# A change to a kernel

A Trainium2 kernel in raw Bass. Each change is traced through the code before it is run; then its result is given, and at the end why.

## The inputs

The reference program's inputs, by name, type and shape:

~~~text
x: float32 [2, 1024, 256]
ctx_1024: float32 [2, 64, 256]
g_xattn: float32 [1]
g_ffn: float32 [1]
L0_xattn_Wq: float32 [256, 16, 64]
L0_xattn_bq: float32 [16, 64]
L0_xattn_Wk: float32 [256, 16, 64]
L0_xattn_bk: float32 [16, 64]
L0_xattn_Wv: float32 [256, 16, 64]
L0_xattn_bv: float32 [16, 64]
L0_xattn_Wo: float32 [16, 64, 256]
L0_xattn_bo: float32 [256]
L0_ffn_W_gate_router: float32 [256, 8]
L0_ffn_expert_bias: float32 [8]
L0_ffn_Wg: float32 [8, 256, 192]
L0_ffn_Wu: float32 [8, 256, 192]
L0_ffn_Wd: float32 [8, 192, 256]
L0_ffn_Wg_s: float32 [256, 192]
L0_ffn_Wu_s: float32 [256, 192]
L0_ffn_Wd_s: float32 [192, 256]
~~~

## The kernel

This version passes the check below. Parts that the changes do not touch are left out, as marked.

~~~python
from contextlib import ExitStack
import concourse.bass as bass
from concourse import mybir
F32 = mybir.dt.float32
F32R = mybir.dt.float32r
I32 = mybir.dt.int32
U32 = mybir.dt.uint32
ALU = mybir.AluOpType
ACT = mybir.ActivationFunctionType
AX_X = mybir.AxisListType.X
P = 128
B, SEQ, D = 2, 1024, 256
KV = 64
H, DH = 16, 64
HP = H // 2
HK = H * KV
KC = D // P
E, F = 8, 192
FH = F // 2
FA = P
FB = F - FA
TOKENS = B * SEQ
T = TOKENS // P
TB = SEQ // P
TOPK = 2
SLOT_TILES = (TOKENS * TOPK + E * (P - 1)) // P
Q = SLOT_TILES + 1
RING = 4
TURNS = 2
ROW = D + 4
REGION = T
PAD_TILE = E * REGION
BATCHES = [(0, 3), (3, 6), (6, 9), (9, 12), (12, 14), (14, 15), (15, 16)]
# ... lines 34 to 40 stand in the diff
FAR = 8192.0
BIG = 3.0e38
def flamingo_layer(nc, x, ctx_kv, g_xattn, g_ffn, Wq, bq, Wk, bk, Wv, bv, Wo, bo,
                   W_router, expert_bias, Wg, Wu, Wd, Wg_s, Wu_s, Wd_s, out):
    stack = ExitStack()
    with stack:
        def sb(name, shape, dt=F32):
            return stack.enter_context(nc.sbuf_tensor(name, shape, dt))
        def sem(name):
            return stack.enter_context(nc.semaphore(name))
        x_sb = sb("x_sb", [P, T, D])
        folded = ExitStack()
        AB_hi, AB_lo = [folded.enter_context(nc.sbuf_tensor(name, [P, B, 2, KC * HK], F32R)) for name in ("AB_hi", "AB_lo")]
        folded.close()
        AB_free = sb("AB_free", [P, 2, B, 2 * KC * HK])
        plane = [AB_free[:, k, 1, :].rearrange("p (t d) -> p t d", d=D) for k in range(TOPK)]
        late_out = plane[1]
        A_hi, A_lo = [AB[:, :, 0, :].rearrange("p b (k n) -> p b k n", k=KC) for AB in (AB_hi, AB_lo)]
        B_hi, B_lo = [AB[:, :, 1, :].rearrange("p b (c d) -> p b c d", d=D) for AB in (AB_hi, AB_lo)]
        q_sum = sb("q_sum", [P, HP])
        q_beta = sb("q_beta", [P, HP])
        Wsh_hi = sb("Wsh_hi", [P, KC, 2 * F + E], F32R)
        Wsh_lo = sb("Wsh_lo", [P, KC, 2 * F + E], F32R)
# ... lines 64 to 110 left out
        ones_r = sb("ones_r", [P, P], F32R)
        before = sb("before", [P, E, E])
# ... lines 113 to 120 left out
        mask = sb("mask", [P, T, E], F32R)
# ... lines 122 to 125 left out
        weight = sb("weight", [P, T, TOPK])
# ... lines 127 to 131 left out
        tile_e = sb("tile_e", [P, Q])
        tile_gap = sb("tile_gap", [1, Q, E])
# ... lines 134 to 144 stand in the diff
        xg = [probs[:, RING * D + k * ROW:RING * D + (k + 1) * ROW] for k in range(RING - 1)]
        xg.append(pT_hi[:, :, :].rearrange("p c s -> p (c s)")[:, 0:ROW].bitcast(F32))
        fold = ExitStack()
        def fb(name, shape, dt=F32):
            return fold.enter_context(nc.sbuf_tensor(name, shape, dt))
        Wk_sb = fb("Wk_sb", [P, KC, H * DH])
        Wq_sb = fb("Wq_sb", [P, KC, H * DH])
        Wv_sb = fb("Wv_sb", [P, KC, H * DH])
        Wo_sb = fb("Wo_sb", [P, HP, D])
# ... lines 154 to 157 left out
        bias_cols = fb("bias_cols", [P, 3 * HP])
        vT = fb("vT", [P, HP, B, P])
        raw_sh = fb("raw_sh", [P, KC, 2 * F + E])
# ... lines 161 to 169 left out
        bank = [stack.enter_context(nc.psum_tensor(f"bank{i}", [P, 512], F32)) for i in range(2, 8)]
        scores_ps = stack.enter_context(nc.psum_tensor("scores_ps", [P, HK], F32))
        pT_ps = bank[0:2]
        att_ps, xT_ps, h_ps, hy_ps = bank[2], bank[3], bank[4], bank[5]
        route = bank[5]
# ... lines 175 to 181 stand in the diff
        late_ps = [[scores_ps[:, 0:512], scores_ps[:, 512:1024], att_ps][z % 3] if z < NB else sum_ps[z - NB] for z in range(T)]
        diag = [late_hid[:, n, 0:P] for n in range(2 * (T - NB))]
        gT_ps = [bank[3], bank[2]]
        eh_ps = [bank[4], scores_ps[:, 0:512]]
        ehT_ps = [bank[5], scores_ps[:, 512:1024]]
        ey_ps = [bank[0], bank[1]]
        rows_dram = nc.dram_tensor("rows_dram", [(PAD_TILE + 1) * P, ROW], F32, kind="Internal").ap()
        routed_dram = nc.dram_tensor("routed_dram", [TOPK * TOKENS, D], F32, kind="Internal").ap()
        ld_ctx = sem("ld_ctx")
        ld_k = [sem(f"ld_k{g}") for g in range(2)]
# ... lines 192 to 197 stand in the diff
        ld_sh = sem("ld_sh")
        ld_d = [sem("ld_d0"), sem("ld_d1")]
# ... lines 200 to 220 left out
        scattered = [sem(f"scattered{k}") for k in range(RING)]
# ... lines 222 to 227 left out
        ehT_done = sem("ehT_done")
        ehT_hi_done = sem("ehT_hi_done")
# ... lines 230 to 236 stand in the diff
        diag_done = sem("diag_done")
        tail_summed = sem("tail_summed")
        tail_copied = sem("tail_copied")
        chunk_turns_done = sem("chunk_turns_done")
        plane0_added = sem("plane0_added")
        plane1_added = sem("plane1_added")
        late_read = sem("late_read")
        const_step = sem("const_step")
        const_half = sem("const_half")
# ... lines 246 to 248 left out
        kv_ps = sem("kv_ps")
        kv_done = sem("kv_done")
# ... lines 251 to 258 left out
        B_hi_done = sem("B_hi_done")
        B_done = sem("B_done")
        wsh_hi_done = sem("wsh_hi_done")
        wsh_done = sem("wsh_done")
# ... lines 263 to 296 left out
        late_added = sem("late_added")
# ... lines 298 to 300 left out
        out_stored = sem("out_stored")
# ... lines 302 to 308 stand in the diff
                step(t, t % 2)
        def expert_loop(eng, step):
            turns = (SLOT_TILES - 5 - 2 * RING) // (TURNS * RING)
# ... lines 312 to 330 left out
        def after(eng, s, n):
            if not isinstance(n, int) or n > 0:
                eng.wait_ge(s, n)
        def store(eng, c):
            b, t = c // (TB // 2), 2 * c % TB
            eng.dma_start(out[b, t * P:(t + 2) * P, :].rearrange("(t p) d -> p t d", p=P),
                          x_sb[:, 2 * c:2 * c + 2, :]).then_inc(out_stored, 16)
        def load_plane(eng, k, t, n, loaded):
            rows = routed_dram[t * TOPK * P:(t + n) * TOPK * P, :].rearrange("(t p k) d -> p t k d", p=P, k=TOPK)
            eng.dma_start(plane[k][:, t:t + n, :], rows[:, :, k, :]).then_inc(loaded, 16)
# ... lines 341 to 352 left out
        def _(sp):
            def load_heads(W_sb, W, g, loaded):
                sp.dma_start(W_sb[:, :, g * GC * P:(g + 1) * GC * P],
                             W[:, g * H // NG:(g + 1) * H // NG, :].rearrange("(k p) h f -> p k (h f)", p=P)).then_inc(loaded[g], 16)
            load_heads(Wq_sb, Wq, 0, ld_q)
            sp.dma_start(ctx_sb[:, :], ctx_kv.rearrange("b s d -> (b s) d")).then_inc(ld_ctx, 16)
            for j, b_in in enumerate((bq, bk, bv)):
                sp.dma_start(bias_rows[j * HP:(j + 1) * HP, :],
                             b_in.rearrange("(c p) f -> c (p f)", p=2)).then_inc(ld_ctx, 16)
            load_heads(Wq_sb, Wq, 1, ld_q)
# ... lines 363 to 380 stand in the diff
            sp.wait_ge(wsh_hi_done, 2)
            for e in range(E):
                q = e % 2
                after(sp, w_lo_done, e - 1)
# ... lines 385 to 389 left out
            for n in range(4):
# ... lines 391 to 397 left out
                                 Wd[2 * n:2 * n + 2, FA:F, :].rearrange("e p d -> p e d")).then_inc(ld_d[n % 2], 16)
# ... lines 399 to 404 stand in the diff
            sp.wait_ge(pads_put, 16)
            def expert_step(j, k, i):
                n = j + RING
                if k % RING == 0 and in_tiles(n):
                    sp.load(src_regs, tile_src[0:1, bass.ds(n, RING)])
                    sources[:] = [sp.snap(r, min_val=0, max_val=PAD_TILE * P) for r in src_regs]
# ... lines 411 to 433 stand in the diff
                sp.wait_ge(scattered[r], 16 * len(range(r, SLOT_TILES, RING)))
            sp.wait_ge(out_stored, 16 * (T // 2))
        @block.gpsimd
        def _(pool):
# ... lines 438 to 441 left out
            nc.gpsimd.memset(half_row[:, :], 0.5).then_inc(const_half, 1)
# ... lines 443 to 472 left out
            def norm_factors(b):
                ts = slice(*NORMS[b])
                pool.wait_ge(mv1_done, NORMS[b][1])
                nc.gpsimd.tensor_scalar(ve1[:, ts], mv1[:, ts, 1], LN_EPS, None, ALU.add).then_inc(ln1_step, 1)
                pool.wait_ge(ln1_step, 4 * b + 1)
                nc.gpsimd.tensor_tensor(rstd1[:, ts], ve1[:, ts], minus_half[:, ts], ALU.pow).then_inc(ln1_step, 1)
                pool.wait_ge(ln1_step, 4 * b + 2)
                nc.gpsimd.tensor_tensor(shift1[:, ts], mv1[:, ts, 0], rstd1[:, ts], ALU.mult).then_inc(ln1_step, 1)
                pool.wait_ge(ln1_step, 4 * b + 3)
                nc.gpsimd.tensor_scalar(shift1[:, ts], shift1[:, ts], -1.0, 1.0, ALU.mult, ALU.add).then_inc(ln1_step, 1)
                pool.wait_ge(ln1_step, 4 * b + 4)
            norm_factors(0)
# ... lines 485 to 492 stand in the diff
                if t >= FIRST:
# ... lines 494 to 503 left out
            def second_norm(w):
                pool.wait_ge(mv2_done, w + 1)
                after(pool, xn2_done, w)
                nc.gpsimd.tensor_tensor(ve2[:, :], mv2[:, 1:2], eps_col[:, :], ALU.add).then_inc(ln2_step, 1)
                nc.gpsimd.tensor_tensor(neg_mean2[:, :], mv2[:, 0:1], minus_one[:, :], ALU.mult).then_inc(ln2_step, 1)
                pool.wait_ge(ln2_step, 4 * w + 1)
                nc.gpsimd.tensor_tensor(rstd2[:, :], ve2[:, :], minus_half[:, 0:1], ALU.pow).then_inc(ln2_step, 1)
                pool.wait_ge(ln2_step, 4 * w + 3)
                nc.gpsimd.tensor_tensor(shift2[:, :], neg_mean2[:, :], rstd2[:, :], ALU.mult).then_inc(ln2_step, 1)
            def step(t, q):
# ... lines 514 to 523 left out
                if inside(m):
                    pool.wait_ge(inv_done, m + 1)
# ... lines 526 to 531 stand in the diff
                    nc.gpsimd.tensor_tensor(W_lo[:, KC * e:KC * (e + 1), :], raw_w[q],
                                            W_hi[:, KC * e:KC * (e + 1), :].bitcast(F32), ALU.subtract).then_inc(w_lo_done, 1)
                if 2 + E <= t < 4 + E:
                    n = t - 2 - E
                    part = slice(4 * n, 4 * n + 4)
                    pool.wait_ge(wd_hi_done, n + 1)
                    nc.gpsimd.tensor_tensor(Wd_lo[:, part, :], raw_d[n % 2][:, :, :, :].rearrange("p e k d -> p (e k) d"),
                                            Wd_hi[:, part, :].bitcast(F32), ALU.subtract).then_inc(wd_lo_done, 1)
# ... lines 540 to 563 left out
        def _(act):
            def norm_x(n):
                for b, (a, _) in enumerate(NORMS):
                    if n == a:
                        act.wait_ge(ln1_step, 4 * b + 4)
                after(act, xT_done, n - 1)
                nc.scalar.activation(xn[n % 2][:, :], x_sb[:, n, :], ACT.Identity,
                                     scale=rstd1[:, n:n + 1], bias=shift1[:, n:n + 1]).then_inc(xn_done, 1)
# ... lines 572 to 584 left out
            act.wait_ge(ld_misc, 64)
# ... lines 586 to 588 left out
            act.wait_ge(gates_done, 2)
# ... lines 590 to 596 stand in the diff
                nc.scalar.activation(Wsh_hi[:, :, :], raw_sh[:, :, :], ACT.Copy).then_inc(wsh_hi_done, 1)
                nc.scalar.activation(Wds[:, :, :], raw_ds[:, :, :], ACT.Copy, scale=half_tgf[0:FH, 0:1]).then_inc(wsh_hi_done, 1)
            def round_upper():
                act.wait_ge(const_route, 10)
                nc.scalar.activation(upper[:, :], upper_f, ACT.Copy).then_inc(upper_done, 1)
            def high_x(u):
                act.wait_ge(xT_done, u + 1)
# ... lines 604 to 609 stand in the diff
            def high_p(t):
                for h in range(2):
                    act.wait_ge(pT_done, 2 * t + h + 1)
                    if h == 0:
                        after(act, att_done, t)
                    nc.scalar.activation(pT_hi[:, 4 * h:4 * h + 4, :],
                                         pT_ps[h][:, :].rearrange("p (c s) -> p c s", c=4),
                                         ACT.Copy).then_inc(pT_hi_done, 1)
# ... lines 618 to 623 left out
            def second_norm(w):
                act.wait_ge(ln2_step, 4 * w + 4)
                after(act, rows_put[w % KEEP], 16 * TOPK * (w // KEEP))
                nc.scalar.activation(xn2[:, w % KEEP, D + TOPK:D + TOPK + 1], pair_row[:, w:w + 1], ACT.Copy)
                nc.scalar.activation(xn2[:, w % KEEP, 0:D], x_sb[:, w, :], ACT.Identity,
                                     scale=rstd2[:, 0:1], bias=shift2[:, 0:1]).then_inc(xn2_done, 1)
# ... lines 630 to 639 left out
            def step(t, q):
# ... lines 641 to 661 left out
                if 2 + E <= t < 6 + E:
                    n = t - 2 - E
                    act.wait_ge(ld_d[n % 2], 48 * (n // 2 + 1))
                    act.wait_ge(att_done, TB)
# ... lines 666 to 682 stand in the diff
                nc.scalar.activation(late_out[:, z, :], late_ps[z][:, 0:D], ACT.Copy).then_inc(late_read, 1)
            gates_of_shared(T - 2)
            second_norm(T - 1)
# ... lines 686 to 695 left out
            def expert_step(j, k, i):
# ... lines 697 to 721 left out
                n = j - (SLOT_TILES - 2 * (T - NB) + 1) if isinstance(j, int) else -1
                if 0 <= n < 2 * (T - NB):
                    if n == 0:
                        act.wait_ge(weights_done, 1)
                        act.wait_ge(const_step, 5)
# ... lines 727 to 732 stand in the diff
                if z % 2:
                    act.wait_ge(tail_copied, z - NB + 1)
                    store(act, z // 2)
        @block.vector
        def _(dve):
            dve.wait_ge(ctxT_ps, 1)
            nc.vector.tensor_copy(ctxT[:, :, :], bank[0][:, 0:KC * P].rearrange("p (k s) -> p k s", k=KC)).then_inc(ctxT_done, 1)
            nc.vector.tensor_scalar(bias_cols[:, 0:HP], bank[0][:, 256:256 + HP], DH ** -0.5 / D, None, ALU.mult).then_inc(ctxT_done, 1)
            nc.vector.tensor_copy(bias_cols[:, HP:3 * HP], bank[0][:, 256 + HP:256 + 3 * HP]).then_inc(ctxT_done, 1)
            dve.wait_ge(ctxT_done, 3)
            for j in range(HP // 2):
                dve.wait_ge(wqT_ps, j + 1)
                nc.vector.tensor_reduce(q_sum[:, 2 * j:2 * j + 2], bank[j][:, :].rearrange("p (c d) -> p c d", c=2),
                                        AX_X, ALU.add).then_inc(q_sum_done, 1)
                dve.wait_ge(q_sum_done, j + 1)
                nc.vector.scalar_tensor_tensor(out=q_beta[:, 2 * j:2 * j + 2], in0=q_sum[:, 2 * j:2 * j + 2],
                                               scalar=-DH ** -0.5 / D, in1=bias_cols[:, 2 * j:2 * j + 2],
                                               op0=ALU.mult, op1=ALU.add).then_inc(q_beta_done, 1)
            dve.wait_ge(zeroed, 2)
            for g in range(NG):
                dve.wait_ge(kv_ps, g + 1)
                for p in range(2):
                    rows = slice(64 * p, 64 * p + 64)
# ... lines 756 to 798 stand in the diff
                steps[0] += 1
                ins.then_inc(route_step, 1)
                dve.wait_ge(route_step, steps[0])
# ... lines 802 to 846 left out
            def tables():
# ... lines 848 to 861 left out
                chain(nc.vector.tensor_tensor(tile_off[:, :], tile_off[:, :], iota_q[0:1, :], ALU.add))
                nc.vector.tensor_scalar(tile_src[:, :], tile_off[:, :], float(PAD_TILE), float(P), ALU.min,
                                        ALU.mult).then_inc(tile_src_done, 1)
                chain(nc.vector.tensor_reduce(tile_e[:, :], cmp_ps, AX_X, ALU.add))
                chain(nc.vector.tensor_scalar(tile_e[:, :], tile_e[:, :], float(E - 1), None, ALU.min))
# ... lines 867 to 876 stand in the diff
                                               op0=ALU.add, op1=ALU.mult).then_inc(gact_done, 1)
                dve.wait_ge(gact_done, v + 1)
                nc.vector.tensor_tensor(late_hid[:, v, :], gate_act[:, :], h_ps[:, F:2 * F], ALU.mult).then_inc(hid_done, 1)
            def stacked_low(low, high, ps):
                nc.vector.tensor_tensor(low, ps[:, 0:P], high[:, 0, :].bitcast(F32), ALU.subtract)
# ... lines 882 to 886 left out
            def second_norm(t):
                dve.wait_ge(att_done, t + 1)
                dve.wait_ge(xn_done, t + 1)
                nc.vector.tensor_tensor(x_sb[:, t, :], att_ps[:, 0:D], x_sb[:, t, :], ALU.add).then_inc(x2_done, 1)
                dve.wait_ge(x2_done, t + 1)
                after(dve, mv2_done, t)
                nc.vector.bn_stats(stats2[:, :], x_sb[:, t, :]).then_inc(stats2_done, 1)
                dve.wait_ge(stats2_done, t + 1)
                after(dve, ln2_step, 4 * t)
                nc.vector.bn_aggr(mv2[:, :], stats2[:, :]).then_inc(mv2_done, 1)
# ... lines 897 to 906 left out
            def sum_rows(m):
                dve.wait_ge(exp_done, m + 1)
                after(dve, inv_done, m)
                nc.vector.tensor_reduce(row_sum[:, :], prob[m % 2][:, :].rearrange("p (h k) -> p h k", k=KV),
                                        AX_X, ALU.add).then_inc(sum_done, 1)
                dve.wait_ge(sum_done, m + 1)
                after(dve, norm_done, m)
                nc.vector.reciprocal(row_inv[:, :], row_sum[:, :]).then_inc(inv_done, 1)
            def max_rows(u):
                dve.wait_ge(scores_done, u + 1)
                after(dve, sub_done, u)
                nc.vector.tensor_reduce(row_max[:, :], by_head, AX_X, ALU.max).then_inc(max_done, 1)
            def subtract(u):
                dve.wait_ge(max_done, u + 1)
                after(dve, pT_done, 2 * u - 2)
                nc.vector.tensor_tensor(prob[u % 2][:, :].rearrange("p (h k) -> p h k", k=KV), by_head,
                                        row_max[:, :].unsqueeze(2).to_broadcast([P, H, KV]),
                                        ALU.subtract).then_inc(sub_done, 1)
            def step(t, q):
# ... lines 926 to 928 left out
                low_p(t)
# ... lines 930 to 937 stand in the diff
                    max_rows(u)
                if inside(w) and t < T - 2:
                    low_xn2(w, 1 - q)
                if inside(u):
                    subtract(u)
# ... lines 943 to 952 left out
            dve.wait_ge(ld_misc, 64)
            chain(nc.vector.tensor_scalar(before[:, :, :], before[:, :, :], 0.0, None, ALU.is_lt))
            nc.vector.tensor_copy(carry[:, :], base_tiles[:, :]).then_inc(carry_done, 1)
# ... lines 956 to 978 stand in the diff
            low_xn2(T - 1, (T - 1) % 2)
# ... lines 980 to 998 left out
            def weigh():
                chain(nc.vector.tensor_tensor(den[:, :], picked[:, :, 0], picked[:, :, 1], ALU.add))
                chain(nc.vector.tensor_scalar(den[:, :], den[:, :], ROUTE_EPS, None, ALU.add))
                chain(nc.vector.reciprocal(den[:, :], den[:, :]))
                chain(nc.vector.tensor_scalar(den[:, :], den[:, :], tgate[:, 1:2], None, ALU.mult))
# ... lines 1004 to 1016 stand in the diff
                ki = (k + 1) % (2 * RING)
                if isinstance(j, int) and j == 4:
                    scores_again()
                if isinstance(j, int) and j == 5:
# ... lines 1021 to 1027 stand in the diff
                    nc.vector.tensor_tensor(xnT_lo[kx][:, :, :], gT_ps[kx][:, 0:D].rearrange("p (k s) -> p k s", k=KC),
                                            xnT_hi[kx][:, :, :].bitcast(F32), ALU.subtract).then_inc(gT_lo_done, 1)
                if in_tiles(j):
                    dve.wait_ge(esilu_done, j + 1)
                    after(dve, ehT_done, j)
                    nc.vector.tensor_tensor(hid[:, 0:F], gate_act[:, :], eh_ps[k % 2][:, F:2 * F], ALU.mult)
                    nc.vector.tensor_tensor(hid[:, F:2 * P], gate_act[:, FA:F], eh_ps[k % 2][:, F + FA:2 * F], ALU.mult).then_inc(ehid_done, 1)
                if in_tiles(n):
                    after(dve, scattered[kn], 16 * ring_turn(j, k, i, 1 - RING))
# ... lines 1037 to 1056 stand in the diff
                    nc.vector.scalar_tensor_tensor(out=x_sb[:, t, :], in0=plane[1][:, t, :], scalar=weight[:, t, 1:2],
                                                   in1=x_sb[:, t, :], op0=ALU.mult, op1=ALU.add).then_inc(plane1_added, 1)
        @block.tensor
        def _(pe):
# ... lines 1061 to 1064 left out
            nc.tensor.transpose(bank[0][:, 256:256 + 3 * HP], bias_rows[:, :], ident[0:3 * HP, 0:3 * HP]).then_inc(ctxT_ps, 1)
            pe.wait_ge(ctxT_done, 3)
            def project(W_sb, loaded):
                for g in range(NG):
                    pe.wait_ge(*loaded[g])
                    for c in range(g * GC, (g + 1) * GC):
                        for k in range(KC):
                            mm = nc.tensor.matmul(bank[4 + g][:, (c % GC) * P:(c % GC + 1) * P],
# ... lines 1073 to 1075 left out
            for j in range(HP // 2):
                if j % NG == 0:
                    pe.wait_ge(ld_q[j // NG], 16)
                for c in (2 * j, 2 * j + 1):
                    for k in range(KC):
                        mm = nc.tensor.transpose(bank[j][:, (c % 2) * D + k * P:(c % 2) * D + (k + 1) * P],
# ... lines 1082 to 1084 left out
            for kc in range(KC):
                for j in range(FOLD_JOBS):
                    n = kc * FOLD_JOBS + j
                    if kc == 0:
                        pe.wait_ge(wqT_done, 2 * j + 2)
                        pe.wait_ge(kv_done, 2 * (j // 2) + 2)
                    for c in (2 * j, 2 * j + 1):
                        mm = nc.tensor.matmul(fold_bank(n)[:, (c % 2) * 256:(c % 2) * 256 + 256],
# ... lines 1093 to 1110 stand in the diff
                if t == 2:
                    pe.wait_ge(wsh_done, 1)
                    pe.wait_ge(wsh_hi_done, 2)
# ... lines 1114 to 1125 left out
            def shared_up(v, q):
# ... lines 1127 to 1129 left out
                for k in range(KC):
                    mm = split_product(h_ps[:, 0:2 * F + E], xn2T_hi[q][:, k, :], xn2T_lo[q][:, k, :],
# ... lines 1132 to 1149 left out
            def count(tiles, done):
                mm = nc.tensor.matmul(count_ps, ones_r[:, :], carry[:, :], start=True, stop=False)
                for t in tiles:
                    mm = nc.tensor.matmul(count_ps, ones_r[:, :], mask[:, t, :], start=False, stop=t == tiles[-1])
# ... lines 1154 to 1166 left out
            def transpose_xn2(w):
                pe.wait_ge(xn2_done, w + 1)
                pe.wait_ge(xT_lo_done, min(w + 4, T))
                for k in range(KC):
                    mm = nc.tensor.transpose(xT_ps[:, k * P:(k + 1) * P], xn2[:, w % KEEP, k * P:(k + 1) * P], ident[:, :])
                mm.then_inc(x2T_done, 1)
            def attention(t):
                after(pe, x2_done, t)
                b = t // TB
# ... lines 1176 to 1181 stand in the diff
                mm.then_inc(att_done, 1)
            def transpose_x(u):
                pe.wait_ge(xn_done, u + 1)
                after(pe, xT_lo_done, u)
                after(pe, x2T_lo_done, u - 3)
                for k in range(KC):
                    mm = nc.tensor.transpose(xT_ps[:, k * P:(k + 1) * P], xn[u % 2][:, k * P:(k + 1) * P], ident[:, :])
                mm.then_inc(xT_done, 1)
            def transpose_p(t):
                pe.wait_ge(norm_done, t + 1)
                for h in range(2):
                    after(pe, pT_lo_done, 2 * t - 1 + h)
                    for c in range(4):
                        mm = nc.tensor.transpose(pT_ps[h][:, c * P:(c + 1) * P],
                                                 prob[t % 2][:, (4 * h + c) * P:(4 * h + c + 1) * P], ident[:, :])
                    mm.then_inc(pT_done, 1)
            def scores(u):
                pe.wait_ge(xT_lo_done, u + 1)
                after(pe, sub_done, u)
                b = u // TB
                for half in range(2):
                    cols = slice(half * 512, half * 512 + 512)
                    acc = scores_ps[:, cols]
                    for k in range(KC):
                        mm = split_product(acc, xnT_hi[u % 2][:, k, :], xnT_lo[u % 2][:, k, :],
                                           A_hi[:, b, k, cols], A_lo[:, b, k, cols], k == 0, k == KC - 1)
                mm.then_inc(scores_done, 1)
# ... lines 1209 to 1228 left out
            pe.wait_ge(A_done, 6)
            project(Wv_sb, [(ld_v, 16)] * NG)
# ... lines 1231 to 1244 stand in the diff
            pe.wait_ge(pT_lo_done, 2 * T)
            late_transpose(0)
# ... lines 1247 to 1253 left out
            pe.wait_ge(x2_done, T)
# ... lines 1255 to 1261 stand in the diff
                late_down(z - 1)
# ... lines 1263 to 1269 left out
            def expert_step(j, k, i):
# ... lines 1271 to 1276 left out
                if in_tiles(n):
                    after(pe, gathered[kn], 16 * (ring_turn(j, k, i, 1) + 1))
                    after(pe, gT_lo_done, n - 1)
                    for c in range(KC):
                        mm = nc.tensor.transpose(gT_ps[(k + 1) % 2][:, c * P:(c + 1) * P], xg[kn][:, c * P:(c + 1) * P], ident[:, :])
                    mm.then_inc(gT_done, 1)
                if in_tiles(j):
                    pe.wait_ge(gT_lo_done, j + 1)
                    after(pe, ehid_done, j - 1)
                    for c in range(KC):
                        mm = split_product(eh_ps[k % 2][:, 0:2 * F], xnT_hi[k % 2][:, c, :], xnT_lo[k % 2][:, c, :],
# ... lines 1288 to 1328 left out
def kernel(**inputs):
# ... lines 1330 to 1335 left out
    for name in _INS:
        a = _np.ascontiguousarray(inputs[name])
        arrays[f"in_{name}_dram"] = a
        args.append(nc.dram_tensor(f"in_{name}_dram", a.shape, _mybir.dt.from_np(a.dtype), kind="ExternalInput").ap())
    args.append(nc.dram_tensor("out_dram", (B, SEQ, D), F32, kind="ExternalOutput").ap())
# ... lines 1341 to 1343 left out
~~~

## The check

Each version is built for the chip and then run in the instruction-level simulator with its race detector on. The run must end, and the outputs must be finite and agree with the reference within bounds. A version can fail by a data race, a semaphore race, a deadlock, NaN or inf, wrong values, a read of memory that it has not written, or a refusal by the build. The simulator fills memory that was never written with NaN and refuses most reads of bytes that still belong to an earlier tile.

## Change 1, to the kernel above

~~~diff
--- before.py
+++ after.py
@@ -34,7 +34,7 @@
 FIRST = 6
 NB = 12
 PLANE = 4
-NORMS = [(0, 2), (2, 8), (8, 12), (12, 14), (14, 16)]
+NORMS = [(0, 2), (2, 8), (8, 11), (11, 16)]
 KEEP = 8
 LN_EPS = 1e-5
 ROUTE_EPS = 1e-20
@@ -134,11 +134,10 @@
         tile_off = sb("tile_off", [1, Q])
         tile_src = sb("tile_src", [1, Q], I32)
         tile_row = sb("tile_row", [1, Q + RING], I32)
-        low_turns = sb("low_turns", [1, RING], I32)
         ring_ahead = sb("ring_ahead", [1, RING])
-        chunk_count = sb("chunk_count", [1, T // PLANE], I32)
-        chunk_slots = sb("chunk_slots", [1, T // PLANE])
-        chunk_turns = sb("chunk_turns", [1, T // PLANE, RING], I32)
+        chunk_count = sb("chunk_count", [1, TOPK, T // PLANE], I32)
+        chunk_slots = sb("chunk_slots", [1, TOPK, T // PLANE])
+        chunk_turns = sb("chunk_turns", [1, TOPK, T // PLANE, RING], I32)
         pad_rows = sb("pad_rows", [P, ROW])
         sct_idx = [sb(f"sct_idx{k}", [P, 1], I32) for k in range(2 * RING)]
         y_sb = [probs[:, k * D:(k + 1) * D] for k in range(RING)]
@@ -175,7 +174,7 @@
         rank_at, count_ps = route[:, 0:4 * E], route[:, 32:32 + E]
         score_at, e_at = route[:, 64:64 + 4 * E], route[:, 96:96 + 4 * TOPK]
         part_ps, ctiles_ps, tiles_ps, end_ps = [route[:, c:c + E] for c in (112, 120, 128, 136)]
-        last_ps = route[:, 144:144 + T]
+        last_ps = route[:, 480:480 + TOPK * T].rearrange("p (k t) -> p k t", t=T)
         cmp_ps = route[:, 160:160 + Q * E].rearrange("p (j e) -> p j e", e=E)
         lhT_ps = [pT_ps[z % 2] if z < NB else bank[2 + (z - NB) % 2] for z in range(T)]
         sum_ps = [bank[4], scores_ps[:, 0:512], scores_ps[:, 512:1024], bank[5]]
@@ -192,6 +191,7 @@
         ld_q = [sem(f"ld_q{g}") for g in range(2)]
         ld_x = [sem(f"ld_x{n}") for n in range(3)]
         ld_v = sem("ld_v")
+        v_done = sem("v_done")
         ld_o = sem("ld_o")
         ld_misc = sem("ld_misc")
         zeroed = sem("zeroed")
@@ -230,7 +230,6 @@
         ehT_lo_done = sem("ehT_lo_done")
         ey_done = sem("ey_done")
         ycopy_done = sem("ycopy_done")
-        low_turns_done = sem("low_turns_done")
         plane0_loaded = [sem(f"plane0_loaded{c}") for c in range(T // PLANE)]
         plane1_loaded = [sem(f"plane1_loaded{c}") for c in range(T // PLANE)]
         weights_done = sem("weights_done")
@@ -302,7 +301,7 @@
         NG = 2
         GC = HP // NG
         FOLD_JOBS = HP // 2
-        B_BANKS = [bank[i] for i in (0, 1, 2, 4, 5)]
+        B_BANKS = [bank[i] for i in (0, 1, 2, 4, 5, 2, 4, 5)]
         def token_loop(step, between=lambda t: None, first=1):
             for t in range(first, T):
                 between(t)
@@ -363,18 +362,18 @@
             for g in range(NG):
                 load_heads(Wk_sb, Wk, g, ld_k)
             sp.dma_start(x_sb[:, 0:2, :], x[0, 0:2 * P, :].rearrange("(t p) d -> p t d", p=P)).then_inc(ld_x[0], 16)
+            sp.dma_start(Wv_sb[:, :, :], Wv.rearrange("(k p) h f -> p k (h f)", p=P)).then_inc(ld_v, 16)
+            sp.dma_start(x_sb[:, 2:TB, :], x[0, 2 * P:, :].rearrange("(t p) d -> p t d", p=P)).then_inc(ld_x[1], 16)
+            sp.dma_start(Wo_sb[:, :, :], Wo.rearrange("(c p) f d -> (p f) c d", p=2)).then_inc(ld_o, 16)
             sp.dma_start(gates[:, 0:1], g_xattn.partition_broadcast(P)).then_inc(ld_misc, 16)
             sp.dma_start(gates[:, 1:2], g_ffn.partition_broadcast(P)).then_inc(ld_misc, 16)
             sp.dma_start(bo_row[:, :], bo.partition_broadcast(1)).then_inc(ld_misc, 16)
             sp.dma_start(expert_b[:, :], expert_bias.partition_broadcast(P)).then_inc(ld_misc, 16)
-            sp.dma_start(Wv_sb[:, :, :], Wv.rearrange("(k p) h f -> p k (h f)", p=P)).then_inc(ld_v, 16)
-            sp.dma_start(x_sb[:, 2:TB, :], x[0, 2 * P:, :].rearrange("(t p) d -> p t d", p=P)).then_inc(ld_x[1], 16)
-            sp.dma_start(Wo_sb[:, :, :], Wo.rearrange("(c p) f d -> (p f) c d", p=2)).then_inc(ld_o, 16)
+            sp.dma_start(x_sb[:, TB:T, :], x[1].rearrange("(t p) d -> p t d", p=P)).then_inc(ld_x[2], 16)
             sp.dma_start(raw_sh[:, :, 0:F], Wg_s.rearrange("(k p) f -> p k f", p=P)).then_inc(ld_sh, 16)
             sp.dma_start(raw_sh[:, :, F:2 * F], Wu_s.rearrange("(k p) f -> p k f", p=P)).then_inc(ld_sh, 16)
             sp.dma_start(raw_sh[:, :, 2 * F:], W_router.rearrange("(k p) e -> p k e", p=P)).then_inc(ld_sh, 16)
             sp.dma_start(raw_ds[:, :, :], Wd_s.rearrange("(k p) d -> p k d", p=FH)).then_inc(ld_sh, 16)
-            sp.dma_start(x_sb[:, TB:T, :], x[1].rearrange("(t p) d -> p t d", p=P)).then_inc(ld_x[2], 16)
             fill_first(sp)
             sp.wait_ge(B_done, HP)
             sp.wait_ge(wsh_done, 1)
@@ -399,6 +398,10 @@
                 fill_next(sp, E - 1 + n)
             src_regs = [sp.alloc_register(f"src{r}") for r in range(RING)]
             sources = []
+            turns = []
+            def turn_values(row):
+                return [sp.value_load(row[:, r:r + 1], min_val=16, max_val=16 * (SLOT_TILES // RING + 1))
+                        for r in range(RING)]
             sp.wait_ge(tile_src_done, 1)
             for r in range(KEEP):
                 sp.wait_ge(rows_put[r], 16 * TOPK * T // KEEP)
@@ -411,23 +414,21 @@
                 if in_tiles(n):
                     after(sp, sct_idx_done, j + 1)
                     sp.dma_start(xg[k % RING][:, :], rows_dram[bass.ds(sources[k % RING], P), :]).then_inc(gathered[k % RING], 16)
+                if isinstance(j, int) and 1 <= j < TOPK * T // PLANE:
+                    sp.wait_ge(chunk_turns_done, 1)
+                    turns.append(turn_values(chunk_turns[0:1, (j - 1) // PLANE, (j - 1) % PLANE, :]))
             expert_loop(sp, expert_step)
-            sp.wait_ge(chunk_turns_done, 1)
-            late_turns = [[sp.value_load(chunk_turns[0:1, c, r:r + 1], min_val=16 * (TOKENS // P // RING), max_val=16 * (SLOT_TILES // RING + 1))
-                           for r in range(RING)] for c in range(T // PLANE)]
-            sp.wait_ge(low_turns_done, 1)
-            turns = [sp.value_load(low_turns[0:1, r:r + 1], min_val=16 * (TOKENS // P // RING), max_val=16 * (SLOT_TILES // RING + 1))
-                     for r in range(RING)]
-            for r in range(RING):
-                sp.wait_ge(scattered[r], turns[r])
-            for c in range(T // PLANE):
-                load_plane(sp, 0, c * PLANE, PLANE, plane0_loaded[c])
-            sp.wait_ge(late_added, NB)
-            for c in range(T // PLANE):
-                for r in range(RING):
-                    sp.wait_ge(scattered[r], late_turns[c][r])
-                load_plane(sp, 1, c * PLANE, PLANE, plane1_loaded[c])
-            for c in range(NB // 2):
+            for k in range(TOPK):
+                for c in range(T // PLANE):
+                    n = k * (T // PLANE) + c
+                    if n == 1:
+                        turns.append(turn_values(chunk_turns[0:1, TOPK - 1, T // PLANE - 1, :]))
+                    for r in range(RING):
+                        sp.wait_ge(scattered[r], turns[n][r])
+                    if k:
+                        sp.wait_ge(late_added, NB)
+                    load_plane(sp, k, c * PLANE, PLANE, (plane1_loaded if k else plane0_loaded)[c])
+            for c in range(4, NB // 2):
                 sp.wait_ge(plane1_added, 2 * (c + 1))
                 store(sp, c)
             for r in range(RING):
@@ -485,8 +486,12 @@
             def between(t):
                 if t == -2:
                     norm_factors(1)
-                if 2 <= t < 5:
-                    norm_factors(t)
+                if t == 0:
+                    norm_factors(2)
+            def shared_low():
+                pool.wait_ge(wsh_hi_done, 1)
+                nc.gpsimd.tensor_tensor(Wsh_lo[:, :, :], raw_sh[:, :, :], Wsh_hi[:, :, :].bitcast(F32),
+                                        ALU.subtract).then_inc(wsh_done, 1)
             def put_rows(t, pair):
                 if t == 0:
                     pool.wait_ge(filled[0], 16 * E)
@@ -526,6 +531,10 @@
                     pr = prob[1 - q][:, :].rearrange("p (h k) -> p h k", k=KV)
                     nc.gpsimd.tensor_tensor(pr, pr, row_inv[:, :].unsqueeze(2).to_broadcast([P, H, KV]),
                                             ALU.mult).then_inc(norm_done, 1)
+                if t == 0:
+                    shared_low()
+                if t == 5:
+                    norm_factors(3)
                 if 2 <= t < 2 + E:
                     e = t - 2
                     pool.wait_ge(w_hi_done, e + 1)
@@ -590,7 +599,7 @@
             def B_high(pairs):
                 for c in pairs:
                     act.wait_ge(B_ps, c + 1)
-                    nc.scalar.activation(B_hi[:, :, c, :], B_BANKS[c % 5][:, :].rearrange("p (b d) -> p b d", b=B),
+                    nc.scalar.activation(B_hi[:, :, c, :], B_BANKS[c][:, :].rearrange("p (b d) -> p b d", b=B),
                                          ACT.Copy, scale=tgate[:, 0:1]).then_inc(B_hi_done, 1)
             def shared_high():
                 act.wait_ge(ld_sh, 64)
@@ -604,6 +613,15 @@
                 after(act, scores_done, u - 1)
                 nc.scalar.activation(xnT_hi[u % 2][:, :, :], xT_ps[:, 0:D].rearrange("p (k s) -> p k s", k=KC),
                                      ACT.Copy).then_inc(xT_hi_done, 1)
+            def finish_v(g):
+                act.wait_ge(zeroed, 3)
+                act.wait_ge(kv_ps, NG + g + 1)
+                for c in range(g * GC, (g + 1) * GC):
+                    for p in range(2):
+                        rows = slice(64 * p, 64 * p + 64)
+                        nc.scalar.activation(vT[rows, c, :, 64 * p:64 * p + 64],
+                                             bank[4 + g][rows, (c % GC) * P:(c % GC + 1) * P].rearrange("q (b k) -> q b k", b=B),
+                                             ACT.Identity, bias=bias_cols[rows, 2 * HP + c:2 * HP + c + 1]).then_inc(v_done, 1)
             def exponentials(m):
                 act.wait_ge(sub_done, m + 1)
                 nc.scalar.activation(prob[m % 2][:, :], prob[m % 2][:, :], ACT.Exp).then_inc(exp_done, 1)
@@ -666,17 +684,21 @@
                     act.wait_ge(scores_done, TB)
                     nc.scalar.activation(Wd_hi[:, 4 * n:4 * n + 4, :], raw_d[n % 2][:, :, :, :].rearrange("p e k d -> p (e k) d"), ACT.Copy).then_inc(wd_hi_done, 1)
             high_x(0)
+            round_upper()
+            high_x(1)
+            B_high([0])
+            exponentials(0)
+            norm_x(2)
+            B_high([1])
+            finish_v(1)
+            high_x(2)
+            B_high([2, 3])
+            exponentials(1)
+            B_high([4])
+            high_p(0)
+            B_high([5, 6, 7])
+            norm_x(3)
             shared_high()
-            high_x(1)
-            norm_x(2)
-            round_upper()
-            B_high(range(0, HP // 2))
-            exponentials(0)
-            B_high(range(HP // 2, HP))
-            high_x(2)
-            high_p(0)
-            exponentials(1)
-            norm_x(3)
             token_loop(step)
             def late_copy(z):
                 act.wait_ge(late_done, z + 1)
@@ -727,6 +749,9 @@
                     nc.scalar.activation(diag[n], ident[:, :], ACT.Copy, scale=weight[:, NB + n // 2, n % 2:n % 2 + 1]).then_inc(diag_done, 1)
             expert_loop(act, expert_step)
             late_hidden(NB + 3)
+            for c in range(4):
+                act.wait_ge(plane1_added, 2 * (c + 1))
+                store(act, c)
             for z in range(NB, T):
                 act.wait_ge(tail_summed, z - NB + 1)
                 nc.scalar.activation(x_sb[:, z, :], late_ps[z][:, 0:D], ACT.Copy).then_inc(tail_copied, 1)
@@ -756,43 +781,38 @@
                     nc.vector.tensor_tensor(kT[g][rows, :, p, :], bank[4 + g][rows, :].rearrange("q (c s) -> q c s", c=GC),
                                             bias_cols[rows, HP + g * GC:HP + (g + 1) * GC].unsqueeze(2).to_broadcast([64, GC, P]),
                                             ALU.add).then_inc(kv_done, 1)
-            def norm_stats(b):
-                for t in range(*NORMS[b]):
+            def norm_stats(tiles):
+                for t in tiles:
                     nc.vector.bn_stats(stats1[:, t, :], x_sb[:, t, :]).then_inc(stats1_done, 1)
-                for t in range(*NORMS[b]):
+                for t in tiles:
                     dve.wait_ge(stats1_done, t + 1)
                     nc.vector.bn_aggr(mv1[:, t, :], stats1[:, t, :]).then_inc(mv1_done, 1)
             dve.wait_ge(ld_x[0], 16)
-            norm_stats(0)
+            norm_stats(range(*NORMS[0]))
             for kc in range(KC):
                 for j in range(FOLD_JOBS):
                     n = kc * FOLD_JOBS + j
                     dve.wait_ge(A_hi_done, n + 1)
                     nc.vector.tensor_tensor(fold_cols(A_lo[:, :, kc, :], j), fold_ps(n),
                                             fold_cols(A_hi[:, :, kc, :], j).bitcast(F32), ALU.subtract).then_inc(A_done, 1)
-            def finish_v():
+            def finish_v(g):
                 dve.wait_ge(zeroed, 3)
-                for g in range(NG):
-                    dve.wait_ge(kv_ps, NG + g + 1)
-                    pairs = slice(g * GC, (g + 1) * GC)
-                    for p in range(2):
-                        rows = slice(64 * p, 64 * p + 64)
-                        nc.vector.tensor_tensor(vT[rows, pairs, :, 64 * p:64 * p + 64],
-                                                bank[4 + g][rows, :].rearrange("q (c b k) -> q c b k", b=B, k=KV),
-                                                bias_cols[rows, 2 * HP + g * GC:2 * HP + (g + 1) * GC].unsqueeze(2).unsqueeze(3)
-                                                .to_broadcast([64, GC, B, KV]), ALU.add).then_inc(kv_done, 1)
+                dve.wait_ge(kv_ps, NG + g + 1)
+                pairs = slice(g * GC, (g + 1) * GC)
+                for p in range(2):
+                    rows = slice(64 * p, 64 * p + 64)
+                    nc.vector.tensor_tensor(vT[rows, pairs, :, 64 * p:64 * p + 64],
+                                            bank[4 + g][rows, :].rearrange("q (c b k) -> q c b k", b=B, k=KV),
+                                            bias_cols[rows, 2 * HP + g * GC:2 * HP + (g + 1) * GC].unsqueeze(2).unsqueeze(3)
+                                            .to_broadcast([64, GC, B, KV]), ALU.add).then_inc(kv_done, 1)
             def B_low(pairs):
                 dve.wait_ge(gates_done, 2)
                 for c in pairs:
                     dve.wait_ge(B_hi_done, c + 1)
                     nc.vector.scalar_tensor_tensor(out=B_lo[:, :, c, :],
-                                                   in0=B_BANKS[c % 5][:, :].rearrange("p (b d) -> p b d", b=B),
+                                                   in0=B_BANKS[c][:, :].rearrange("p (b d) -> p b d", b=B),
                                                    scalar=tgate[:, 0:1], in1=B_hi[:, :, c, :].bitcast(F32),
                                                    op0=ALU.mult, op1=ALU.subtract).then_inc(B_done, 1)
-            def shared_low():
-                dve.wait_ge(wsh_hi_done, 1)
-                nc.vector.tensor_tensor(Wsh_lo[:, :, :], raw_sh[:, :, :], Wsh_hi[:, :, :].bitcast(F32),
-                                        ALU.subtract).then_inc(wsh_done, 1)
             dve.wait_ge(const_step, 5)
             steps = [0]
             def chain(ins):
@@ -867,10 +887,8 @@
                 nc.vector.tensor_scalar(tile_row[:, 0:Q], tile_e[0:1, :], float(KC), None,
                                         ALU.mult).then_inc(tile_row_done, 1)
                 for c in range(T // PLANE):
-                    nc.vector.tensor_reduce(chunk_slots[:, c:c + 1], last_ps[0:1, 0:(c + 1) * PLANE], AX_X, ALU.add)
-                chain(nc.vector.tensor_scalar(low_turns[:, :], ring_ahead[:, :], start_f[0:1, E - 1:E], None, ALU.add))
-                nc.vector.tensor_scalar(low_turns[:, :], low_turns[:, :], RING.bit_length() - 1, 4, ALU.logical_shift_right,
-                                        ALU.logical_shift_left).then_inc(low_turns_done, 1)
+                    total = nc.vector.tensor_reduce(chunk_slots[:, :, c], last_ps[0:1, :, 0:(c + 1) * PLANE], AX_X, ALU.add)
+                chain(total)
             def hidden(v):
                 dve.wait_ge(tanh_done, v + 1)
                 nc.vector.scalar_tensor_tensor(out=gate_act[:, :], in0=tanh_g[:, :], scalar=1.0, in1=h_ps[:, 0:F],
@@ -930,8 +948,7 @@
                 if inside(m):
                     sum_rows(m)
                 if 1 <= t < 4:
-                    dve.wait_ge(ld_x[2], 16)
-                    norm_stats(t + 1)
+                    norm_stats(range(9 + 2 * t, min(11 + 2 * t, T)))
                 if inside(v):
                     hidden(v)
                 if inside(u):
@@ -956,23 +973,27 @@
             dve.wait_ge(carry_done, 1)
             low_x(0)
             dve.wait_ge(ld_x[1], 16)
-            norm_stats(1)
-            finish_v()
-            shared_low()
+            norm_stats(range(*NORMS[1]))
+            finish_v(0)
+            dve.wait_ge(ld_x[2], 16)
+            norm_stats(range(*NORMS[2]))
             max_rows(0)
             subtract(0)
             low_x(1)
-            B_low(range(0, HP // 2))
+            B_low([0])
             sum_rows(0)
-            B_low(range(HP // 2, HP))
+            B_low([1])
+            max_rows(1)
+            B_low([2])
+            subtract(1)
+            B_low([3, 4])
             low_x(2)
+            sum_rows(1)
             low_p(0)
-            max_rows(1)
-            subtract(1)
-            second_norm(0)
-            sum_rows(1)
+            B_low([5, 6, 7])
             max_rows(2)
             subtract(2)
+            second_norm(0)
             token_loop(step)
             place(4)
             choose(5)
@@ -1004,13 +1025,19 @@
                 nc.vector.tensor_tensor(weight[:, :, :], picked[:, :, :], den[:, :].unsqueeze(2).to_broadcast([P, T, TOPK]),
                                         ALU.mult).then_inc(weights_done, 1)
             def count_chunks():
-                chain(nc.vector.tensor_scalar(chunk_count[:, :], chunk_slots[:, :], float(P - 1), None, ALU.add))
-                chain(nc.vector.tensor_scalar(chunk_count[:, :], chunk_count[:, :], P.bit_length() - 1, None, ALU.logical_shift_right))
-                chain(nc.vector.tensor_scalar(chunk_slots[:, :], chunk_count[:, :], start_f[0:1, E - 1:E], None, ALU.add))
-                chain(nc.vector.tensor_tensor(chunk_turns[:, :, :], chunk_slots[:, :].unsqueeze(2).to_broadcast([1, T // PLANE, RING]),
-                                              ring_ahead[:, :].unsqueeze(1).to_broadcast([1, T // PLANE, RING]), ALU.add))
-                nc.vector.tensor_scalar(chunk_turns[:, :, :], chunk_turns[:, :, :], RING.bit_length() - 1, 4, ALU.logical_shift_right,
+                chain(nc.vector.tensor_scalar(chunk_count[:, :, :], chunk_slots[:, :, :], float(P - 1), None, ALU.add))
+                chain(nc.vector.tensor_scalar(chunk_count[:, :, :], chunk_count[:, :, :], P.bit_length() - 1, None, ALU.logical_shift_right))
+                chain(nc.vector.tensor_tensor(chunk_slots[:, :, :], chunk_count[:, :, :],
+                                              start_f[0:1, E - TOPK:E].unsqueeze(2).to_broadcast([1, TOPK, T // PLANE]), ALU.add))
+                chain(nc.vector.tensor_tensor(chunk_turns[:, :, :, :], chunk_slots[:, :, :].unsqueeze(3).to_broadcast([1, TOPK, T // PLANE, RING]),
+                                              ring_ahead[:, :].unsqueeze(1).unsqueeze(1).to_broadcast([1, TOPK, T // PLANE, RING]), ALU.add))
+                nc.vector.tensor_scalar(chunk_turns[:, :, :, :], chunk_turns[:, :, :, :], RING.bit_length() - 1, 4, ALU.logical_shift_right,
                                         ALU.logical_shift_left).then_inc(chunk_turns_done, 1)
+            def add_low(c):
+                dve.wait_ge(plane0_loaded[c], 16)
+                for t in range(c * PLANE, (c + 1) * PLANE):
+                    nc.vector.scalar_tensor_tensor(out=x_sb[:, t, :], in0=plane[0][:, t, :], scalar=weight[:, t, 0:1],
+                                                   in1=x_sb[:, t, :], op0=ALU.mult, op1=ALU.add).then_inc(plane0_added, 1)
             def expert_step(j, k, i):
                 n, d = j + 1, j - 1
                 kn, kx = (k + 1) % RING, (k + 1) % 2
@@ -1021,7 +1048,7 @@
                     pick()
                 if isinstance(j, int) and j == 6:
                     weigh()
-                if isinstance(j, int) and j == 7:
+                if isinstance(j, int) and j == -2:
                     count_chunks()
                 if in_tiles(n):
                     dve.wait_ge(gT_hi_done, n + 1)
@@ -1037,20 +1064,17 @@
                     nc.vector.scalar_tensor_tensor(out=sct_idx[ki][:, :], in0=xg[kn][:, D:D + 1], scalar=tile_e[:, bass.ds(n, 1)],
                                                    in1=xg[kn][:, D + TOPK:D + TOPK + 1], op0=ALU.not_equal,
                                                    op1=ALU.add).then_inc(sct_idx_done, 1)
+                if isinstance(j, int) and j == SLOT_TILES:
+                    dve.wait_ge(late_added, NB)
+                    dve.wait_ge(weights_done, 1)
+                    add_low(0)
                 if in_tiles(d):
                     dve.wait_ge(ehT_hi_done, d + 1)
                     stacked_low(hT_lo, hT_hi, ehT_ps[kx]).then_inc(ehT_lo_done, 1)
             expert_loop(dve, expert_step)
-            def add_low(c):
-                dve.wait_ge(plane0_loaded[c], 16)
-                for t in range(c * PLANE, (c + 1) * PLANE):
-                    nc.vector.scalar_tensor_tensor(out=x_sb[:, t, :], in0=plane[0][:, t, :], scalar=weight[:, t, 0:1],
-                                                   in1=x_sb[:, t, :], op0=ALU.mult, op1=ALU.add).then_inc(plane0_added, 1)
-            dve.wait_ge(late_added, NB)
-            dve.wait_ge(weights_done, 1)
             for c in range(NB // PLANE):
-                add_low(c)
-            for c in range(NB // PLANE):
+                if c:
+                    add_low(c)
                 dve.wait_ge(plane1_loaded[c], 16)
                 for t in range(c * PLANE, (c + 1) * PLANE):
                     dve.wait_ge(plane0_added, t + 1)
@@ -1093,18 +1117,21 @@
                                               WqT[:, c, kc * P:(kc + 1) * P], kT[c // GC][:, c % GC, :, :],
                                               start=True, stop=True)
                     mm.then_inc(A_ps, 1)
-            def fold_v():
-                pe.wait_ge(const_half, 1)
-                pe.wait_ge(ld_misc, 64)
-                pe.wait_ge(ld_o, 16)
-                pe.wait_ge(kv_done, 4 * NG)
-                for c in range(HP):
-                    after(pe, B_done, c - 4)
+            def fold_v(pairs):
+                for c in pairs:
+                    if c == 0:
+                        pe.wait_ge(const_half, 1)
+                        pe.wait_ge(ld_misc, 64)
+                        pe.wait_ge(ld_o, 16)
+                        pe.wait_ge(kv_done, 2 * NG + 2)
+                    if c == GC:
+                        pe.wait_ge(v_done, 2 * GC)
+                    after(pe, B_done, c - 2 if c >= 5 else 0)
                     for b in range(B):
                         if c == 0:
                             nc.tensor.matmul(B_BANKS[0][:, b * D:(b + 1) * D], half_row[:, :], bo_row[:, :],
                                              start=True, stop=False)
-                        mm = nc.tensor.matmul(B_BANKS[c % 5][:, b * D:(b + 1) * D], vT[:, c, b, :], Wo_sb[:, c, :],
+                        mm = nc.tensor.matmul(B_BANKS[c][:, b * D:(b + 1) * D], vT[:, c, b, :], Wo_sb[:, c, :],
                                               start=(c > 0), stop=True)
                     mm.then_inc(B_ps, 1)
             def between(t):
@@ -1176,6 +1203,8 @@
                 for c in range(HP):
                     if c % 4 == 0:
                         pe.wait_ge(pT_lo_done, 2 * t + c // 4 + 1)
+                    if t == 0:
+                        pe.wait_ge(B_done, max(c + 1, 6))
                     mm = split_product(att_ps[:, 0:D], pT_hi[:, c, :], pT_lo[:, c, :],
                                        B_hi[:, b, c, :], B_lo[:, b, c, :],
                                        c == 0, c == HP - 1)
@@ -1231,14 +1260,15 @@
             pe.wait_ge(A_done, KC * FOLD_JOBS)
             scores(0)
             transpose_x(1)
-            fold_v()
+            fold_v([0, 1])
+            scores(1)
             transpose_x(2)
-            pe.wait_ge(B_done, HP - 1)
+            fold_v([2, 3, 4, 5])
+            pe.wait_ge(B_done, 2)
             transpose_p(0)
-            scores(1)
-            pe.wait_ge(B_done, HP)
+            fold_v([6, 7])
+            scores(2)
             attention(0)
-            scores(2)
             token_loop(step, between)
             rank(4)
             shared_up(T - 2, T % 2)
@@ -1255,7 +1285,7 @@
             late_transpose(3)
             late_down(2)
             rank(6)
-            nc.tensor.matmul(last_ps, ones_r[:, :], mask[:, :, E - 1], start=True, stop=True)
+            nc.tensor.matmul(last_ps, ones_r[:, :], mask[:, :, E - TOPK:E].rearrange("p t k -> p k t"), start=True, stop=True)
             count(range(*BATCHES[6]), count_ps_done)
             for z in range(4, NB):
                 late_transpose(z)
~~~

### Trace

**Step 1. Hunks in order.**
- `NORMS` goes from five groups to four; the `norm_factors` calls move.
- `low_turns` goes; `chunk_count`, `chunk_slots`, `chunk_turns` gain a `TOPK` dimension.
- `last_ps` moves to columns 480:512 of `bank[5]`.
- Semaphore `v_done` is added, `low_turns_done` removed.
- `B_BANKS` has eight entries: banks 0,1,2,4,5,2,4,5.
- SP load order changes; turn values are read at j = 1..7, plane loads merge, SP stores only c = 4,5.
- Pool takes `shared_low`.
- ACT takes `finish_v(1)`, a new prologue order, and stores c = 0..3.
- DVE splits `norm_stats`, `finish_v`, `B_low`; `count_chunks` moves to j = -2, `add_low(0)` to j = 39.
- PE splits `fold_v`, moves `scores`, widens the `last_ps` matmul.

**Step 2. Norm groups.** Is every tile's statistic made before its factor? DVE gives 0..1, 2..7, 8..10 in the prologue. `range(9 + 2 * t, min(11 + 2 * t, T))` gives 11,12 at t=1, 13,14 at t=2 and 15 at t=3. `mv1_done` therefore reaches 11, then 16, the values in `NORMS[b][1]`. Pool's `norm_factors(3)` at t=5 waits for 16, which DVE reaches at t=3 without needing it. `ln1_step` ends at 16. ACT waits 4b+4 when n is 0, 2, 8 or 11. The removed `ld_x[2]` wait now stands before tiles 8..10 on the same queue.

**Step 3. `last_ps`.** SLOT_TILES is 5112//128 = 39, so Q = 40 and `cmp_ps` is 160:480. `last_ps` needs 32 columns, 480:512, ending exactly at the 2 KiB bank edge. Its `start=True` clears only bits, not neighbours' data, as the Trainium skill's PSUM page says. The moving operand has two free dimensions with steps 1 and E, giving [k, t] columns.

**Step 4. V split.** `kv_done` is 4 after K, and DVE's `finish_v(0)` makes it 6, equal to `2 * NG + 2`. This covers `vT` pairs 0..3 and the reads of `bank[4]`. ACT writes pairs 4..7, two row halves each: `v_done` = 8 = `2 * GC`, awaited at c=4, the first use of pair 4 and of `bank[5]`. Are `bias_cols` ordered for ACT? ACT waits on `kv_ps`, incremented by PE after `pe.wait_ge(ctxT_done, 3)`. Shapes are [64, 2, 64] on both sides, with a per-partition bias on the same rows.

**Step 5. Bank reuse in the fold.** c=5 reuses `bank[2]` after B_done 3 (c=2 finished), c=6 reuses `bank[4]` after 4, c=7 reuses `bank[5]` after 5. `transpose_p(0)` writes banks 0,1 after B_done 2. `attention(0)` writes `bank[2]` after `max(c + 1, 6)`, hence after c=5 was read, and reaches 8 at c=7. Each `B_low` follows its `B_hi_done`, so ACT and DVE do not read one bank at once.

**Step 6. Does the prologue cycle?**
- PE: scores(0), x(1), fold 0,1. ACT passes high_x(1), B_high 0, exp(0), norm_x(2), B_high 1, finish_v(1). DVE passes subtract(0), low_x(1), B_low 0, sum 0, B_low 1.
- PE: scores(1) needs xT_lo 2 and sub 1, both present. x(2) needs xn 3, present. Fold 2..4 passes with `v_done`; ACT high_x(2), B_high 2,3.
- DVE max(1) needs scores 2; B_low 2 raises B_done to 3, freeing fold 5. subtract(1) frees ACT exp(1), B_high 4; B_low 3,4 raises B_done to 5.
- `transpose_p(0)` needs Pool's first normalisation, fed by sum 0. Fold 6,7 follows; scores(2) needs xT_lo 3 and sub 2.
- DVE sum(1) and low_p(0) precede B_low 5..7, matched by ACT high_p(0), B_high 5..7. attention(0) then runs; DVE's `second_norm(0)` comes last.

No circle appears. Pool's loop start is left out; `t == -2` in the retained code shows it begins early enough.

**Step 7. `shared_low` on Pool.** At t=0 it waits `wsh_hi_done`; ACT gives it after norm_x(3), which needs nothing from Pool's t=0 step. Operands are all SBUF, so Pool may take them. PE waits `wsh_done` at t=2, and SP waits it before refilling the fold's memory. That memory's other new accessor, ACT `finish_v`, precedes `B_done` 8 through PE.

**Step 8. Turn values.** `chunk_slots[:, k, c]` counts expert 6+k in the first 4(c+1) tiles. Plane 0 needs experts up to 6 and plane 1 up to 7; adding `start_f[0:1, E - TOPK:E]` gives the tile bound. The use assumes plane 0 is the lower expert, as the removed `low_turns` did. Is `min_val=16` true? Chunk 0 holds 512 tokens, each with a slot counted in the bound, so at least 4 tiles and 16 per ring. The tensor_tensor pattern has three free dimensions, which the removed `finish_v` also used. `total` alone is chained, but the reduces finish on one FIFO queue and the consumer waits for the last. `count_chunks` at j=-2 needs the loop to begin by then; SP's `n = j + RING` implies a start at -4, though those lines are left out.

**Step 9. SP order and registers.** j=1..7 appends indices 0..6; index 7, [1,3], is appended at n==1, before its use. 28 values live at once against 20 earlier; the register count is not stated, and the deferred eighth read lowers the peak.

**Step 10. `add_low(0)` at j=39.** Could it await tile 38, whose `ehT_lo` comes after it? The bound is at most the start of expert 7. If expert 7 is empty, seven experts fill at most (4096+889)//128 = 38 tiles; otherwise its start is at most 38. So tile 37 is the last needed, and its `ehT_lo` was made at j=38. `late_added` comes from left-out lines; nothing printed makes it depend on DVE's j=39. SP reached the load because its last gather is at j=34.

**Step 11. Tail.** ACT stores c=0..3 after `plane1_added` 2..8; DVE reaches those without ACT's tail. Stores total 4+2+2 = 8, matching `16 * (T // 2)`. Plane 1 still waits `late_added`, protecting `late_out`. Each of DVE's plane-1 adds follows `plane0_added`.

**Step 12. Weighing.** No printed line shows a fault. The riskiest new access is PE's reuse of banks 2, 4 and 5, closed by `after(pe, B_done, c - 2 if c >= 5 else 0)` and `pe.wait_ge(B_done, max(c + 1, 6))`. The residue is SP's registers and the hidden producer of `late_added`. The forecast is a pass.

Verdict before the run: it passes the check (chance of passing: 79 in 100).

### Result

The version passed the check.

## Why change 1 passed

A near version failed with a data race:

~~~text
PsumBankConflict: PSUM bank conflict (core 0): PE WRITE(bank4) and the earlier DVE READ(bank4) both use PSUM bank 2, partitions 0-31, and nothing orders them: the earlier instruction is DVE instruction #68 and engine PE is only synchronized with DVE instructions through #66.
[cut]
~~~

From that version to this one:

~~~diff
--- before.py
+++ after.py
@@ -1205,5 +1205,5 @@
                         pe.wait_ge(pT_lo_done, 2 * t + c // 4 + 1)
                     if t == 0:
-                        pe.wait_ge(B_done, c + 1)
+                        pe.wait_ge(B_done, max(c + 1, 6))
                     mm = split_product(att_ps[:, 0:D], pT_hi[:, c, :], pT_lo[:, c, :],
                                        B_hi[:, b, c, :], B_lo[:, b, c, :],
~~~

The place most easily broken is `attention(0)`. `att_ps` is `bank[2]`, the tensor named `bank4`, and the new `B_BANKS` puts fold pairs c=2 and c=5 in that bank. DVE's `B_low` reads pair 5 there; the read is complete only when `B_done` is 6.

Nothing earlier on PE reaches 6: the last fold, c=7, waits `c - 2` = 5. With `pe.wait_ge(B_done, c + 1)` the first matmul into `att_ps` waited for 1 only. It could therefore write while `B_low` of pair 5 read. `max(c + 1, 6)` makes that first write wait for 6; at c=6 and 7 it rises to 7 and 8 for pairs 6 and 7.

The message names a PE write and an unordered DVE read of `bank4`, #68, with PE synchronized through #66. Likely the pair is that matmul and `B_low` of pair 5; the instruction kinds are not printed. The rule comes from the message and the Trainium skill's PSUM page: two engines in one bank and quadrant must be ordered.

Before this change `pe.wait_ge(B_done, HP)` stood ahead of `attention(0)` and covered every pair.

The trace in hindsight. The forecast was right. Step 5 decided it: it put pair 5 in `bank[2]`, gave c=7 a wait of 5, and tied `max(c + 1, 6)` to the read of c=5; step 12 named the same lines. The pass settles step 9's register doubt and, in the simulator, step 10's doubt on `late_added`; it says nothing of the latter on a chip. Among the steps that rested on left-out lines are 6 (Pool's loop start), 8 (where the expert loop begins, and that plane 0 is the lower expert) and 10 (the producer of `late_added`).

To carry over. When a whole-set wait is replaced by per-item waits and PSUM banks are reused, check for each bank's next writer that its first wait covers the last reader of that bank, not only the item whose data it consumes.
